# A change to a kernel

A Trainium2 kernel in Tile for eight cores. Each change is traced through the code before it is run; then its result is given, and at the end why.

## The reference

~~~python
import numpy as np
import jax
import jax.numpy as jnp
def _softmax(x, axis=-1):
    return jax.nn.softmax(x, axis=axis)
def _gelu(x):
    return jax.nn.gelu(x, approximate=True)
def _silu(x):
    return jax.nn.silu(x)
def _sigmoid(x):
    return jax.nn.sigmoid(x)
def _layernorm(x, axis=-1, eps=1e-05):
    m = jnp.mean(x, axis=axis, keepdims=True)
    v = jnp.var(x, axis=axis, keepdims=True)
    return (x - m) / jnp.sqrt(v + eps)
def _scatter_add(tgt, idx, src, axis=0):
    return tgt.at[idx].add(src)
def _segment_sum(src, seg, n):
    return jax.ops.segment_sum(src, seg, n)
kernel_name = 'mk_seq_preln_d1_jaxref_r8_f7ae14'
def setup_float32(seed: int=0):
    np.random.seed(seed)
    _w = jnp.asarray
    def _L0_attn_setup():
        import jax, jax.numpy as jnp
        import numpy as np
        DIM = 128
        HEADS = 16
        NEG = 10000000000.0
        def split_heads(v, heads):
            b, s, d = v.shape
            hd = d // heads
            v = v.reshape(b, s, hd, heads)
            return jnp.transpose(v, (0, 3, 1, 2))
        def merge_heads(v):
            b, h, s, hd = v.shape
            v = jnp.transpose(v, (0, 2, 3, 1))
            return v.reshape(b, s, h * hd)
        key = jax.random.key(0)
        kx, kq, kk, kv, ko = jax.random.split(key, 5)
        x = jax.random.normal(kx, (2, 256, DIM), dtype=jnp.float32)
        qw = 0.05 * jax.random.normal(kq, (DIM, DIM), dtype=jnp.float32)
        kw = 0.05 * jax.random.normal(kk, (DIM, DIM), dtype=jnp.float32)
        vw = 0.05 * jax.random.normal(kv, (DIM, DIM), dtype=jnp.float32)
        ow = 0.05 * jax.random.normal(ko, (DIM, DIM), dtype=jnp.float32)
        return {'x': x, 'qw': qw, 'kw': kw, 'vw': vw, 'ow': ow}
    _L0_attn_in = _L0_attn_setup()
    def _L0_ffn_setup():
        import jax, jax.numpy as jnp
        import numpy as np
        D_MODEL, D_FF, N_EXPERTS, TOP_K = (128, 512, 8, 2)
        B, S = (2, 256)
        key = jax.random.key(0)
        ks = jax.random.split(key, 7)
        scale = 0.02
        return {'x': jax.random.normal(ks[0], (B, S, D_MODEL), dtype=jnp.float32), 'W1': jax.random.normal(ks[1], (N_EXPERTS, D_MODEL, D_FF), dtype=jnp.float32) * scale, 'b1': jnp.zeros((N_EXPERTS, D_FF), dtype=jnp.float32), 'W2': jax.random.normal(ks[2], (N_EXPERTS, D_FF, D_MODEL), dtype=jnp.float32) * scale, 'b2': jnp.zeros((N_EXPERTS, D_MODEL), dtype=jnp.float32), 'Wg': jax.random.normal(ks[3], (D_MODEL, N_EXPERTS), dtype=jnp.float32) * scale, 'bg': jnp.zeros((N_EXPERTS,), dtype=jnp.float32)}
    _L0_ffn_in = _L0_ffn_setup()
    _d = {'L0_attn_x': _L0_attn_in['x'], 'L0_attn_qw': _L0_attn_in['qw'], 'L0_attn_kw': _L0_attn_in['kw'], 'L0_attn_vw': _L0_attn_in['vw'], 'L0_attn_ow': _L0_attn_in['ow'], 'L0_ffn_W1': _L0_ffn_in['W1'], 'L0_ffn_b1': _L0_ffn_in['b1'], 'L0_ffn_W2': _L0_ffn_in['W2'], 'L0_ffn_b2': _L0_ffn_in['b2'], 'L0_ffn_Wg': _L0_ffn_in['Wg'], 'L0_ffn_bg': _L0_ffn_in['bg']}
    _x0 = _d['L0_attn_x']
    _d['L0_attn_x'] = jax.random.normal(jax.random.fold_in(jax.random.key(0), 1), (4, 512, 128), dtype=_x0.dtype)
    del _x0
    return _d
def reference_float32(L0_attn_x, L0_attn_qw, L0_attn_kw, L0_attn_vw, L0_attn_ow, L0_ffn_W1, L0_ffn_b1, L0_ffn_W2, L0_ffn_b2, L0_ffn_Wg, L0_ffn_bg):
    def _L0_attn_ref(x, qw, kw, vw, ow):
        import jax, jax.numpy as jnp
        import numpy as np
        DIM = 128
        HEADS = 16
        NEG = 10000000000.0
        def split_heads(v, heads):
            b, s, d = v.shape
            hd = d // heads
            v = v.reshape(b, s, hd, heads)
            return jnp.transpose(v, (0, 3, 1, 2))
        def merge_heads(v):
            b, h, s, hd = v.shape
            v = jnp.transpose(v, (0, 2, 3, 1))
            return v.reshape(b, s, h * hd)
        b, s, d = x.shape
        Q = split_heads(x @ qw, HEADS)
        K = split_heads(x @ kw, HEADS)
        V = split_heads(x @ vw, HEADS)
        score = jnp.einsum('bhqd,bhkd->bhqk', Q, K) / jnp.sqrt(jnp.float32(d))
        causal = jnp.tril(jnp.ones((1, 1, s, s), dtype=score.dtype))
        score = score - NEG * (1.0 - causal)
        weights = jax.nn.softmax(score, axis=-1)
        attn = jnp.einsum('bhqk,bhkd->bhqd', weights, V)
        return merge_heads(attn) @ ow
    def _L0_ffn_ref(x, W1, b1, W2, b2, Wg, bg):
        import jax, jax.numpy as jnp
        import numpy as np
        D_MODEL, D_FF, N_EXPERTS, TOP_K = (128, 512, 8, 2)
        B, S = (2, 256)
        Bx, Sx, d = x.shape
        E = W1.shape[0]
        logits = jnp.einsum('bsd,de->bse', x, Wg) + bg
        topk_scores, topk_idx = jax.lax.top_k(logits, TOP_K)
        topk_scores = jax.nn.softmax(topk_scores, axis=-1)
        tokens = x.reshape(-1, d)
        idx_flat = topk_idx.reshape(-1, TOP_K)
        sc_flat = topk_scores.reshape(-1, TOP_K)
        comb = (jax.nn.one_hot(idx_flat, E, dtype=x.dtype) * sc_flat[..., None]).sum(axis=1)
        h = jnp.einsum('td,edf->etf', tokens, W1) + b1[:, None, :]
        even = (jnp.arange(E) % 2 == 0)[:, None, None]
        a = jnp.where(even, jax.nn.gelu(h, approximate=False), jax.nn.silu(h))
        y = jnp.einsum('etf,efd->etd', a, W2) + b2[:, None, :]
        out = jnp.einsum('te,etd->td', comb, y)
        return out.reshape(Bx, Sx, d)
    x = L0_attn_x
    x = x + _L0_attn_ref(_layernorm(x, axis=-1), L0_attn_qw, L0_attn_kw, L0_attn_vw, L0_attn_ow)
    x = x + _L0_ffn_ref(_layernorm(x, axis=-1), L0_ffn_W1, L0_ffn_b1, L0_ffn_W2, L0_ffn_b2, L0_ffn_Wg, L0_ffn_bg)
    return x
_drawn_inputs = setup_float32
def setup_float32(seed=0):
    import zlib
    import numpy as np
    out = dict(_drawn_inputs(seed))
    spreads = {'L0_ffn_b1': (0.0, 0.461), 'L0_ffn_b2': (0.0, 0.1), 'L0_ffn_bg': (0.0, 0.1)}
    factors = {'L0_attn_qw': 8.0, 'L0_attn_kw': 8.0}
    for name, (base, spread) in spreads.items():
        noise = np.random.default_rng([zlib.crc32(name.encode()), seed]).standard_normal(out[name].shape)
        drawn = base * np.exp(spread * noise) if base else spread * noise
        out[name] = jnp.asarray(drawn.astype(out[name].dtype))
    for name, factor in factors.items():
        out[name] = (out[name] * factor).astype(out[name].dtype)
    return out
def setup_inputs():
    return {k: jnp.asarray(v).astype(jnp.bfloat16) for k, v in setup_float32(0).items()}
def reference(**inputs):
    out = reference_float32(**{k: v.astype(jnp.float32) for k, v in inputs.items()})
    return jax.tree.map(lambda v: v.astype(jnp.bfloat16), out)
~~~

## The kernel

This version passes the check below.

~~~python
import contextlib
import numpy as np
import ml_dtypes
import concourse.bass as bass
from concourse import mybir
from concourse.libnrt import (
    PhysicalAddress,
    get_dma_mask_from_physical,
    logical_to_physical_core_id,
)
BF = mybir.dt.bfloat16
F32 = mybir.dt.float32
AF = mybir.ActivationFunctionType
OP = mybir.AluOpType
ET = mybir.EngineType
H, HD, E = 16, 8, 8
EPS = 1e-5
def bc(ap, dim, n):
    shape = list(ap.shape)
    shape[dim] = n
    return ap.broadcast_to(shape)
def input_shard_spec():
    return {"L0_attn_x": (("core_a", "core_b"), None, None)}
def _masks():
    m = np.zeros((2, 128, 64), dtype=np.float32)
    pk = np.arange(64)[:, None]
    pq = np.arange(64)[None, :]
    for own in range(2):
        for kp in range(2):
            keep = (2 * pk + kp) <= (2 * pq + own)
            m[own, kp * 64 : (kp + 1) * 64] = np.where(keep, 3.0e38, 0.0)
    return m.astype(ml_dtypes.bfloat16)
def _masks_q():
    m = np.zeros((2, 128, 2, 128), dtype=np.float32)
    pq = np.arange(128)[:, None]
    for own in range(2):
        for b in range(2):
            for kp in range(2):
                keep = 2 * (64 * b + np.arange(64)[None, :]) + kp <= 2 * pq + own
                m[own, :, b, kp * 64 : (kp + 1) * 64] = np.where(keep, 3.0e38, -3.0e38)
    return m.astype(ml_dtypes.bfloat16)
LO, HI = 1.0e-30, 1.0e30
def _head_mask():
    s = 1.0 / np.sqrt(np.float32(128.0))
    r = np.arange(128)
    m = np.zeros((128, 4), dtype=np.float32)
    m[r, (r % 32) // 8] = s
    return m
def kernel(tc, ins, outs):
    nc = tc.nc
    x = ins["L0_attn_x"]
    out = outs[0]
    mask_d = nc.inline_tensor(_masks(), name="mask_c")
    maskq_d = nc.inline_tensor(_masks_q(), name="maskq_c")
    ident_d = nc.inline_tensor(np.eye(128, dtype=np.float32).astype(ml_dtypes.bfloat16), name="ident_c")
    cst = np.zeros((128, 24), dtype=np.float32)
    cst[:, 0:8] = -np.arange(8, dtype=np.float32) * 2.0 ** -21
    cst[:, 8:16] = np.where(np.arange(8) % 2 == 0, 1.0, 0.5)
    cst[:, 16:20] = _head_mask()
    cst[0:8, 20] = np.where(np.arange(8) % 2 == 0, 1.0, 2.0)
    cst_d = nc.inline_tensor(cst, name="const_c")
    zero_d = nc.inline_tensor(np.zeros((1, 4104), dtype=ml_dtypes.bfloat16), name="zero_c")
    with contextlib.ExitStack() as es:
        sb = es.enter_context(tc.sbuf_pool(name="sb", bufs=1))
        ps = es.enter_context(tc.psum_pool(name="ps", bufs=3))
        pm = es.enter_context(tc.psum_pool(name="pm", bufs=2))
        _body(tc, nc, ins, x, out, (mask_d, maskq_d), ident_d, cst_d, zero_d, es, sb, ps, pm)
def _body(tc, nc, ins, x, out, masks_d, ident_d, cst_d, zero_d, es, sb, ps, pm):
    es.enter_context(tc.manual_schedule(engines={ET.PE, ET.Activation, ET.DVE, ET.Pool, ET.SP}))
    mask_d, maskq_d = masks_d
    V_, S_, G_, T_, Y_ = nc.vector, nc.scalar, nc.gpsimd, nc.tensor, nc.sync
    turn = [0]
    def stile(shape, dt, name):
        turn[0] += 1
        return ps.tile(shape, dt, name=name, offset=4096 * ((turn[0] - 1) % 3), bufs=1)
    x_all = [sb.tile([128, 2, 128], BF, name=f"x_all{j}") for j in range(2)]
    xv = x[0].rearrange("(j p r) d -> j p r d", j=2, p=128, r=2)
    wk = sb.tile([128, 128], BF, name="wk")
    wq = sb.tile([128, 128], BF, name="wq")
    wv = sb.tile([128, 128], BF, name="wv")
    wo = sb.tile([128, 128], BF, name="wo")
    ident = sb.tile([128, 128], BF, name="ident")
    cg = sb.tile([128, 24], F32, name="cg")
    mask = sb.tile([128, 64], BF, name="mask")
    maskq = sb.tile([128, 256], BF, name="maskq")
    x_own = sb.tile([128, 2, 128], BF, name="x_own")
    w1 = sb.tile([128, E, 512], BF, name="w1")
    w1b = sb.tile([128, E, 512], BF, name="w1b")
    wg = sb.tile([128, 8], BF, name="wg")
    wgb = sb.tile([128, 8], BF, name="wgb")
    w2 = sb.tile([128, E, 4, 128], BF, name="w2")
    b2 = sb.tile([128, E, 128], BF, name="b2")
    b2e = sb.tile([8, 128], BF, name="b2e")
    b2o = sb.tile([128, 128], BF, name="b2o")
    b2x = sb.tile([128, 4, 128], BF, name="b2x")
    w1v = ins["L0_ffn_W1"][:, :, :].rearrange("e d f -> d e f")
    hm = cg[:, 16:20]
    Y_.dma_start(out=x_all[0][:], in_=xv[0])
    S_.dma_start(out=x_all[1][:], in_=xv[1])
    G_.dma_start(out=ident[:], in_=ident_d[:])
    Y_.dma_start(out=wk[:], in_=ins["L0_attn_kw"][:, :])
    S_.dma_start(out=wq[:], in_=ins["L0_attn_qw"][:, :])
    G_.dma_start(out=cg[:], in_=cst_d[:])
    S_.preload_act_table_set("natural_log_exp_and_others")
    par64 = (T_.partition_id() % 2) * 64
    Y_.dma_start(out=wv[:], in_=ins["L0_attn_vw"][:, :])
    G_.dma_start(out=wg[1:128, :], in_=ins["L0_ffn_Wg"][1:128, :])
    G_.dma_start(out=wg[0:1, :], in_=ins["L0_ffn_bg"][:].rearrange("(o e) -> o e", o=1))
    G_.memset(wgb[0:1, :], 0.0)
    G_.dma_start(out=wgb[1:128, :], in_=bc(ins["L0_ffn_Wg"][0:1, :], 0, 127))
    par_s = Y_.partition_id() % 2
    Y_.dma_start(out=mask[:], in_=mask_d[bass.ds(par_s, 1)].rearrange("o p q -> (o p) q"))
    xo = x[0].rearrange("(j p r) d -> r p j d", j=2, p=128, r=2)
    def big(hlf):
        e4 = slice(1 - hlf, 8, 2)
        Y_.dma_start(out=w1[1:128, e4, :], in_=w1v[1:128, e4, :])
        Y_.dma_start(out=w1b[1:128, e4, :], in_=bc(w1v[0:1, e4, :], 0, 127))
    def late_loads():
        Y_.dma_start(out=b2[0:1], in_=ins["L0_ffn_b2"][:, :].rearrange("(o e) d -> o e d", o=1))
        Y_.dma_start(out=w1[0:1, :, :], in_=ins["L0_ffn_b1"][:, :].rearrange("(o e) f -> o e f", o=1))
        Y_.dma_start(out=w1b[0:1, :, :], in_=zero_d[:, 0:4096].rearrange("o (e f) -> o e f", e=8))
        big(0)
        Y_.dma_start(out=b2e[:], in_=ins["L0_ffn_b2"][:, :])
        Y_.dma_start(out=x_own[:], in_=xo[bass.ds(par_s, 1)].rearrange("o p j d -> (o p) j d"))
        Y_.dma_start(out=wo[:], in_=ins["L0_attn_ow"][:, :])
        big(1)
        Y_.dma_start(out=w2[:], in_=ins["L0_ffn_W2"][:, :, :].rearrange("e (p f) d -> p e f d", f=4))
        Y_.dma_start(out=maskq[:], in_=maskq_d[bass.ds(par_s, 1)].rearrange("o q b k -> (o q) (b k)"))
    warm = sb.tile([128, 512], BF, name="warm")
    KT = sb.tile([128, 4, 128], BF, name="KT")
    combb = sb.tile([128, 128], BF, name="combb")
    V = sb.tile([128, 4, H, 9], BF, name="V")
    P0 = [sb.tile([128, 4, 256], BF, name=f"P0_{r}") for r in range(4)]
    P1 = [sb.tile([128, 2, 512], BF, name=f"P1_{r}") for r in range(8)]
    G = sb.tile([128, 4, 2, 2, 128], BF, name="G")
    xn2 = [sb.tile([128, 128], BF, name=f"xn2_{j}") for j in range(2)]
    ones = sb.tile([128, 1], BF, name="ones")
    epsc = sb.tile([128, 1], F32, name="epsc")
    mh = sb.tile([128, 1], F32, name="mh")
    V_.memset(warm[:], 0.0)
    V_.memset(epsc[:], EPS)
    V_.memset(mh[:], -0.5)
    wps = stile([128, 2, 512], F32, "wps")
    def dummy(n, cols=512):
        for _ in range(n):
            T_.matmul(wps[:, 0, 0:cols], warm[:, 0:128], warm[:, 0:cols], start=True, stop=True)
    dummy(5)
    for t in P0 + P1:
        V_.memset(t[:, :, 0:64], 0.0)
    V_.memset(V[:, :, :, 8:9], 1.0)
    for j in range(2):
        V_.memset(xn2[j][:, 0:1], 1.0)
    V_.memset(b2[:], 0.0)
    V_.memset(ones[:], 1.0)
    late_loads()
    xT = sb.tile([128, 4, 128], BF, name="xT")
    Qx = [sb.tile([128, 4, 128], BF, name=f"Qx{j}") for j in range(2)]
    wq_p = sb.tile([128, 128], BF, name="wqp")
    wk_p = sb.tile([128, 128], BF, name="wkp")
    wv_p = wv[:].rearrange("k (d h) -> k h d", h=H)
    mv = [sb.tile([128, 2, 2], F32, name=f"mv{j}") for j in range(2)]
    rs = [sb.tile([128, 2, 1], F32, name=f"rs{j}") for j in range(2)]
    xn = [sb.tile([128, 2, 128], BF, name=f"xn{j}") for j in range(2)]
    def stats(j):
        st = sb.tile([128, 2, 6], F32, name=f"st{j}")
        for r in range(2):
            V_.bn_stats(st[:, r, :], x_all[j][:, r, :])
        for r in range(2):
            V_.bn_aggr(mv[j][:, r, :], st[:, r, :])
        for r in (slice(0, 1), slice(1, 2)) if j == 0 else (slice(0, 2),):
            S_.activation(rs[j][:, r], mv[j][:, r, 1:2], AF.Ln, bias=epsc[:], scale=1.0)
        for r in (slice(0, 1), slice(1, 2)) if j == 0 else (slice(0, 2),):
            S_.activation(rs[j][:, r], rs[j][:, r], AF.Exp, scale=-0.5)
    def norm(j, r, eng=V_):
        eng.tensor_scalar(xn[j][:, r, :], x_all[j][:, r, :], mv[j][:, r, 0:1], rs[j][:, r, :], OP.subtract, OP.mult)
    def trans(j):
        pt_ = stile([128, 2048], BF, "pt")
        pt = pt_[:, 0:256].rearrange("p (r q) -> p r q", r=2)
        for r in range(2):
            T_.transpose(pt[:, r, :], xn[j][:, r, :], ident[:])
        return pt
    def xt_evac(j, pt):
        V_.tensor_copy(
            xT[:, 2 * j : 2 * j + 2, :].rearrange("d b (r q) -> d r b q", r=2),
            pt.rearrange("d r (b q) -> d r b q", b=2),
        )
    def kq_mm(j):
        if j == 0:
            pq = pm.tile([128, 512], F32, name="pq", tag="m")[:]
            pk = pm.tile([128, 512], F32, name="pk", tag="m")[:]
        else:
            pkq = pm.tile([128, 512], F32, name="pkq", tag="m")
            pk, pq = pkq[:, 0:256], pkq[:, 256:384]
        T_.matmul(pq[:, 0:128], wq_p[:], xT[:, 2 * j : 2 * j + 2, bass.ds(par64, 64)])
        T_.matmul(pk[:, 0:256], wk_p[:], xT[:, 2 * j : 2 * j + 2, :])
        return pk, pq
    def k_evac(eng, j, pk):
        eng(KT[:, 2 * j : 2 * j + 2, :], pk[:, 0:256].rearrange("p (b k) -> p b k", b=2))
    def q_evac(j, pq, i0, n):
        V_.tensor_tensor(
            Qx[j][:, i0 : i0 + n, :],
            bc(pq[:, 0:128].unsqueeze(1), 1, n),
            bc(hm[:, i0 : i0 + n].unsqueeze(2), 2, 128),
            OP.mult,
        )
    def v_mm(j):
        pv = pm.tile([128, 2, 128], F32, name="pv", tag="m")
        for b in range(2):
            T_.matmul(pv[:, b, :], xT[:, 2 * j + b, :], wv_p)
        return pv
    def v_evac(j, pv):
        V_.tensor_copy(
            V[:, 2 * j : 2 * j + 2, :, 0:8].rearrange("k b h d -> k (b h) d"),
            pv[:].rearrange("k b (h d) -> k (b h) d", d=8),
        )
    attn = [sb.tile([128, 128], BF, name=f"attn{j}") for j in range(2)]
    rounds = [(0, gp, ip) for ip in range(2) for gp in range(2)] + [(1, gp, i) for i in range(4) for gp in range(2)]
    O = [None, None]
    m1 = mask[:].unsqueeze(1)
    def S1(dst, g, i, j, blk, q0):
        T_.matmul(
            dst,
            KT[32 * g : 32 * g + 32, blk, :],
            Qx[j][32 * g : 32 * g + 32, i, q0:128],
            start=True,
            stop=True,
            skip_group_check=True,
        )
    def S(r):
        j, _, ip = rounds[r]
        s = [stile([128, 2, 512], F32, "s") for _ in range(2)]
        if j == 0:
            for i2 in range(2):
                for blk, c0, q0, n in ((0, 64, 0, 128), (1, 0, 64, 64)):
                    for g in range(4):
                        c = 192 * i2 + c0
                        S1(s[g // 2][:, g % 2, c : c + n], g, 2 * ip + i2, 0, blk, q0)
        else:
            for blk, c0, q0, n in ((3, 0, 64, 64), (2, 64, 0, 128), (0, 192, 0, 128), (1, 320, 0, 128)):
                for g in range(4):
                    S1(s[g // 2][:, g % 2, c0 : c0 + n], g, ip, 1, blk, q0)
        return s
    def ex(r, s):
        j = rounds[r][0]
        if j == 0:
            S_.activation(
                P0[r][:].rearrange("k (g i) c -> k g i c", g=2)[:, :, :, 64:256],
                s[:, :, 0:384].rearrange("k g (i c) -> k g i c", i=2),
                AF.Exp,
            )
        else:
            S_.activation(P1[r - 4][:, :, 64:512], s[:, :, 0:448], AF.Exp)
    def mk(r):
        t, n = (P0[r], 4) if r < 4 else (P1[r - 4], 2)
        dv = t[:, :, 64:192].rearrange("k h (s q) -> k h s q", s=2)
        V_.tensor_tensor(dv, dv, bc(bc(m1.unsqueeze(1), 1, n), 2, 2), OP.min)
    def PV(r):
        j, gp, ip = rounds[r]
        if O[j] is None:
            O[j] = pm.tile([128, H, 9], F32, name="O", tag="m")
        if j == 0:
            todo = [((2 * gp + gg) * 4 + 2 * ip + i2, P0[r][:, gg * 2 + i2, :], ((0, 128), (1, 0)))
                    for gg in range(2) for i2 in range(2)]
        else:
            todo = [((2 * gp + gg) * 4 + ip, P1[r - 4][:, gg, :], ((0, 256), (1, 384), (2, 128), (3, 0)))
                    for gg in range(2)]
        for hh, p, blks in todo:
            for n, (blk, c) in enumerate(blks):
                T_.matmul(O[j][:, hh, :], p[:, c : c + 128], V[:, blk, hh, :],
                          start=(n == 0), stop=(n == len(blks) - 1))
    rc = [sb.tile([128, H, 1], F32, name=f"rc{j}") for j in range(2)]
    def fin_a(j):
        V_.reciprocal(rc[j][:], O[j][:, :, 8:9])
    def fin_b(j):
        V_.tensor_tensor(
            attn[j][:].rearrange("q (d h) -> q h d", h=H), O[j][:, :, 0:8], bc(rc[j][:], 2, 8), OP.mult
        )
    x1 = [sb.tile([128, 128], F32, name=f"x1_{j}") for j in range(2)]
    xn2T = [sb.tile([128, 128], BF, name=f"xn2T{j}") for j in range(2)]
    comb = [sb.tile([128, 8], F32, name=f"comb{j}") for j in range(2)]
    atS = [sb.tile([128, 128], BF, name=f"atS{j}") for j in range(2)]
    mv2 = [sb.tile([128, 2], F32, name=f"mv2{j}") for j in range(2)]
    rs2 = [sb.tile([128, 1], F32, name=f"rs2{j}") for j in range(2)]
    def small(j, shape, dt, name):
        return pm.tile(shape, dt, name=name, tag="m")
    def mid_t(j):
        at = small(j, [128, 128], BF, "at")
        T_.transpose(at[:], attn[j][:], ident[:])
        return lambda: V_.tensor_copy(atS[j][:], at[:])
    pos = [None, None]
    def mid_p(j):
        pos[j] = small(j, [128, 160], F32, "po")
        T_.matmul(pos[j][:, 0:128], atS[j][:], wo[:])
    def mid_o(j):
        po = pos[j][:, 0:128]
        V_.tensor_tensor(x1[j][:], po, x_own[:, j, :], OP.add)
        st = sb.tile([128, 6], F32, name=f"st2{j}")
        V_.bn_stats(st[:], x1[j][:])
        V_.bn_aggr(mv2[j][:], st[:])
        V_.tensor_scalar(rs2[j][:], mv2[j][:, 1:2], EPS, None, OP.add)
        if not j:
            mid_r(j)
    def mid_r(j):
        G_.tensor_tensor(rs2[j][:], rs2[j][:], mh[:], OP.pow)
    def mid_n(j):
        V_.tensor_scalar(xn2[j][:, 1:128], x1[j][:, 1:128], mv2[j][:, 0:1], rs2[j][:], OP.subtract, OP.mult)
    xts = [None, None]
    def mid_xt(j):
        xts[j] = small(j, [128, 128], BF, "xt")
        T_.transpose(xts[j][:], xn2[j][:], ident[:])
    def mid_xe(j):
        V_.tensor_copy(xn2T[j][:], xts[j][:])
    def mid_x(j):
        mid_xt(j)
        mid_xe(j)
    L = [sb.tile([128, 8], F32, name=f"L{j}") for j in range(2)]
    t8 = [sb.tile([128, 8], F32, name=f"t8{j}") for j in range(2)]
    gb = [sb.tile([128, 1], F32, name=f"gb{j}") for j in range(2)]
    th = [sb.tile([128, 8], F32, name=f"th{j}") for j in range(2)]
    gps = [None, None]
    def gate_mm(j):
        gps[j] = small(j, [128, 40], F32, "gp")
        T_.matmul(gps[j][:, 0:8], xn2T[j][:], wg[:])
    def gate_l(j):
        V_.tensor_tensor(L[j][:], gps[j][:, 0:8], cg[:, 0:8], OP.add)
    def gate_a(j):
        V_.max(t8[j][:], L[j][:])
        G_.tensor_scalar(gb[j][:], t8[j][:, 0:1], t8[j][:, 1:2], -0.5, OP.add, OP.mult)
    def gate_t(j):
        S_.activation(th[j][:], L[j][:], AF.Tanh, bias=gb[j][:], scale=1.0)
    cT = sb.tile([128, 128], BF, name="cT")
    cmb = [sb.tile([128, 8], F32, name=f"cm{j}") for j in range(2)]
    def gate_c(j, doubled):
        c = cmb[j]
        G_.tensor_scalar(c[:], L[j][:], t8[j][:, 1:2], 0.5, OP.is_ge, OP.mult)
        if doubled:
            G_.tensor_tensor(c[:], c[:], cg[:, 8:16], OP.mult)
    def gate_u(j):
        u = sb.tile([128, 8], F32, name=f"cu{j}")
        G_.tensor_scalar(u[:], th[j][:], 1.0, None, OP.add)
        G_.tensor_tensor(comb[j][:], u[:], cmb[j][:], OP.mult)
        if j:
            G_.tensor_tensor(combb[:, 0:8], u[:], cmb[j][:], OP.mult)
    def gate_b(j, doubled):
        gate_c(j, doubled)
        gate_u(j)
    ok = [sb.tile([128, 2, H], BF, name=f"ok{j}") for j in range(2)]
    okc = sb.tile([128, 2 * H], BF, name="okc")
    cnt = sb.tile([1, 1], mybir.dt.int32, name="cnt")
    def ok_rows(j):
        r = rc[j][:].rearrange("q h o -> q (h o)")
        G_.tensor_scalar(ok[j][:, 0], r, 1.0 / HI, None, OP.is_gt)
        G_.tensor_scalar(ok[j][:, 1], r, 1.0 / LO, None, OP.is_lt)
        G_.tensor_tensor(okc[:, j * H : (j + 1) * H], ok[j][:, 0], ok[j][:, 1], OP.mult)
    def ok_count(dst):
        T_.matmul(dst, ones[:], okc[:], start=True, stop=True, skip_group_check=True)
    def ok_sum(dst):
        with nc.allow_low_precision(reason="a count of at most 4096"):
            V_.reduce_sum(out=cnt[:], in_=dst, axis=mybir.AxisListType.X)
    def load_ok(engines):
        return nc.values_load(
            cnt[0:1, 0:1], engines=engines, skip_runtime_bounds_check_because="it is only compared, never an address"
        )
    def attn_max(j):
        O[j] = pm.tile([128, H, 9], F32, name="O", tag="m")
        nb = 2 + 2 * j
        for hh in range(H):
            g, i = hh // 4, hh % 4
            sq = stile([128, 2, 512], F32, "sq")[:, 0, 0 : nb * 128]
            T_.matmul(sq, Qx[j][32 * g : 32 * g + 32, i, :], KT[32 * g : 32 * g + 32, 0:nb, :])
            sm = sb.tile([128, 512], F32, name="sm", tag="sm", bufs=2)[:, 0 : nb * 128]
            n0 = 256 * j
            if j:
                V_.tensor_copy(sm[:, 0:n0], sq[:, 0:n0])
            V_.tensor_tensor(sm[:, n0 : n0 + 256], sq[:, n0 : n0 + 256], maskq[:], OP.min)
            mx = sb.tile([128, 1], F32, name="mx", tag="mx", bufs=2)
            V_.reduce_max(out=mx[:], in_=sm, axis=mybir.AxisListType.X)
            V_.tensor_scalar(mx[:], mx[:], -1.0, None, OP.mult)
            pr = sb.tile([128, 512], BF, name="pr", tag="pr", bufs=2)
            S_.activation(pr[:, 0 : nb * 128], sm, AF.Exp, bias=mx[:])
            pT = stile([128, 2048], BF, "pT")
            for b in range(nb):
                T_.transpose(pT[:, b * 128 : (b + 1) * 128], pr[:, b * 128 : (b + 1) * 128], ident[:])
            pS = sb.tile([128, 512], BF, name="pS", tag="pS", bufs=2)
            V_.tensor_copy(pS[:, 0 : nb * 128], pT[:, 0 : nb * 128])
            for b in range(nb):
                T_.matmul(O[j][:, hh, :], pS[:, b * 128 : (b + 1) * 128], V[:, b, hh, :],
                          start=(b == 0), stop=(b == nb - 1))
    res = [sb.tile([128, 128], BF, name=f"res{j}") for j in range(2)]
    def h_new():
        return stile([128, 2, 4, 128], F32, "h")
    def h1_mm(j, h, ei, e):
        for f in range(4):
            T_.matmul(h[:, ei, f, :], w1[:, e, f::4], xn2T[j][:])
    def h_mm(j, es_):
        h = h_new()
        for ei, e in enumerate(es_):
            h1_mm(j, h, ei, e)
        return h
    def gelu(h, k, n):
        a = sb.tile([128, n, 4, 128], BF, name="ag", tag=f"ag{n}", bufs=6)
        S_.activation(a[:], h[:, k : k + n], AF.Gelu)
        return a
    def silu_t(h):
        a = sb.tile([128, 2, 4, 128], BF, name="at", tag="at", bufs=2)
        S_.activation(a[:], h[:], AF.Silu)
        return a
    def tanh(h, k):
        t = sb.tile([128, 4, 128], BF, name="t", tag="t", bufs=4)
        S_.activation(t[:], h[:, k], AF.Tanh, scale=0.5)
        return t
    def silu(t, h, k):
        a = sb.tile([128, 4, 128], BF, name="as", tag="as", bufs=8)
        V_.scalar_tensor_tensor(a[:], t[:], 1.0, h[:, k], OP.add, OP.mult)
        return a
    def y_new(bank=None):
        if bank is None:
            return pm.tile([128, 4, 128], F32, name="y", tag="m")
        return ps.tile([128, 4, 128], F32, name="yb", offset=2048 * bank, bufs=1)
    def y_bank(j, es_, doubled=False, bank=None, bias=True):
        y = y_new(bank)
        if bias:
            y_b2(j, y, es_, 0, doubled)
        return y
    def y_b2(j, y, es_, k, doubled=False):
        n = len(es_)
        b = b2x[:, es_[0] // 2 : es_[0] // 2 + n, :] if doubled else b2[:, es_[0] : es_[-1] + 1 : 2, :]
        T_.matmul(y[:, k : k + n, :], xn2T[j][:], b, start=True, stop=False, skip_group_check=True)
    def y_mm(y, a, e, start=False):
        for f in range(4):
            T_.matmul(y, a[:, f, :], w2[:, e, f, :], start=(start and f == 0), stop=(f == 3), skip_group_check=True)
    def y_acc(j, y, k, e, src, dst):
        if src is None:
            V_.tensor_scalar(dst[:], y[:, k, :], comb[j][:, e : e + 1], None, OP.mult)
        else:
            V_.scalar_tensor_tensor(dst[:], y[:, k, :], comb[j][:, e : e + 1], src[:], OP.mult, OP.add)
    prods = []
    def y_prod(j, y, es_):
        p = sb.tile([128, 4, 128], F32, name=f"p{len(prods)}")
        st = es_[1] - es_[0]
        cm = comb[j][:, es_[0] : es_[-1] + 1 : st]
        V_.tensor_tensor(p[:], y[:], bc(cm.unsqueeze(2), 2, 128), OP.mult)
        prods.append(p)
        return p
    def y_prod_act(j, y, es_):
        p = sb.tile([128, 4, 128], F32, name=f"p{len(prods)}")
        for k, e in enumerate(es_):
            S_.activation(p[:, k], y[:, k], AF.Copy, scale=comb[j][:, e : e + 1])
        prods.append(p)
        return p
    def p0_add(a, b):
        G_.tensor_tensor(a, a, b, OP.add)
    def wsub(e, eng=G_):
        eng.tensor_tensor(w1[:, e, :], w1[:, e, :], w1b[:, e, :], OP.subtract)
    stats(0)
    G_.tensor_copy(wk_p[:].rearrange("k (h d) -> k h d", h=H), wk[:].rearrange("k (d h) -> k h d", h=H))
    G_.tensor_copy(wq_p[:].rearrange("k (h d) -> k h d", h=H), wq[:].rearrange("k (d h) -> k h d", h=H))
    G_.memset(G[:], 0.0)
    G_.memset(b2x[:], 0.0)
    G_.memset(b2o[:], 0.0)
    G_.memset(combb[:], 0.0)
    cc = es.enter_context(tc.collective(replica_groups=[list(range(8))], shared_outs=[G[:]], sems=2))
    G_.tensor_tensor(wg[:], wg[:], wgb[:], OP.subtract)
    for e in (1, 3, 5):
        wsub(e)
    stats(1)
    norm(0, 0)
    norm(0, 1)
    pt0 = [pm.tile([128, 1024], BF, name="pt0", tag="m")[:, 0:128], stile([128, 2048], BF, "pt0")[:, 0:128]]
    for r in range(2):
        T_.transpose(pt0[r], xn[0][:, r, :], ident[:])
    norm(1, 0)
    for r, copy in ((0, S_.copy), (1, V_.tensor_copy)):
        copy(xT[:, 0:2, 64 * r : 64 * r + 64], pt0[r].rearrange("d (b q) -> d b q", b=2))
    dummy(1)
    pk0, pq0 = kq_mm(0)
    norm(1, 1)
    k_evac(S_.copy, 0, pk0)
    q_evac(0, pq0, 0, 1)
    q_evac(0, pq0, 1, 1)
    pt1 = trans(1)
    s = {}
    s[0], s[1] = S(0)
    xt_evac(1, pt1)
    pv0 = v_mm(0)
    q_evac(0, pq0, 2, 2)
    ex(0, s[0])
    v_evac(0, pv0)
    pk1, pq1 = kq_mm(1)
    mk(0)
    ex(1, s[1])
    s[2], s[3] = S(2)
    PV(0)
    k_evac(V_.tensor_copy, 1, pk1)
    q_evac(1, pq1, 0, 2)
    mk(1)
    ex(2, s[2])
    ex(3, s[3])
    s[4], s[5] = S(4)
    PV(1)
    mk(2)
    PV(2)
    q_evac(1, pq1, 2, 2)
    mk(3)
    pv1 = v_mm(1)
    PV(3)
    v_evac(1, pv1)
    fin_a(0)
    fin_b(0)
    ex(4, s[4])
    mk(4)
    ex(5, s[5])
    s[6], s[7] = S(6)
    e_at = mid_t(0)
    PV(4)
    e_at()
    mk(5)
    ex(6, s[6])
    mk(6)
    mid_p(0)
    s[8], s[9] = S(8)
    PV(5)
    mid_o(0)
    wsub(7)
    wsub(0)
    wsub(2)
    ok_rows(0)
    ex(7, s[7])
    PV(6)
    mk(7)
    ex(8, s[8])
    s[10], s[11] = S(10)
    PV(7)
    mk(8)
    mid_n(0)
    ex(9, s[9])
    mid_xt(0)
    mk(9)
    V_.tensor_scalar(b2o[0:8], b2e[:], cg[0:8, 20:21], None, OP.mult)
    PV(8)
    mid_xe(0)
    gate_mm(0)
    hA = h_new()
    h1_mm(0, hA, 0, 1)
    PV(9)
    h1_mm(0, hA, 1, 3)
    ex(10, s[10])
    mk(10)
    PV(10)
    wsub(4, V_)
    ex(11, s[11])
    mk(11)
    PV(11)
    wsub(6, V_)
    hB = h_mm(0, (5, 7))
    fin_a(1)
    gate_l(0)
    fin_b(1)
    gate_a(0)
    ok_rows(1)
    a13 = silu_t(hA)
    e_at = mid_t(1)
    hC = h_new()
    h1_mm(0, hC, 0, 0)
    e_at()
    a57 = silu_t(hB)
    gate_t(0)
    gate_c(0, False)
    mid_p(1)
    h1_mm(0, hC, 1, 2)
    y0a = y_bank(0, (1, 3, 5, 7))
    y_mm(y0a[:, 0], a13[:, 0], 1)
    y_mm(y0a[:, 1], a13[:, 1], 3)
    mid_o(1)
    mid_r(1)
    gate_u(0)
    hD = h_mm(0, (4, 6))
    a0 = gelu(hC, 0, 1)
    a2 = gelu(hC, 1, 1)
    y_mm(y0a[:, 2], a57[:, 0], 5)
    y_mm(y0a[:, 3], a57[:, 1], 7)
    mid_n(1)
    a46 = gelu(hD, 0, 2)
    mid_x(1)
    p0a = y_prod(0, y0a, (1, 3, 5, 7))
    def h1(e, bank):
        h = ps.tile([128, 1, 4, 128], F32, name=f"h{e}", offset=2048 * bank, bufs=1)
        h1_mm(1, h, 0, e)
        return h
    p0b = sb.tile([128, 4, 128], F32, name="p0b")
    def prod2(y, k, e0):
        cm = comb[0][:, e0 : e0 + 3 : 2]
        V_.tensor_tensor(p0b[:, k : k + 2], y[:, k : k + 2], bc(cm.unsqueeze(2), 2, 128), OP.mult)
    def y_pair(y, e0):
        p = sb.tile([128, 2, 128], BF, name=f"pp{e0}")
        cm = comb[1][:, e0 : e0 + 3 : 2]
        V_.tensor_tensor(p[:], y[:, 0:2], bc(cm.unsqueeze(2), 2, 128), OP.mult)
        return p
    def y_one(y, e, eng):
        p = sb.tile([128, 1, 128], BF, name=f"po{e}")
        c = comb[1][:, e : e + 1]
        if eng is S_:
            S_.activation(p[:, 0], y, AF.Copy, scale=c)
        else:
            V_.tensor_scalar(p[:, 0], y, c, None, OP.mult)
        return p
    h = {}
    y0b = y_bank(0, (0, 2, 4, 6), bank=3)
    y_mm(y0b[:, 0], a0[:, 0], 0)
    h[1] = h1(1, 2)
    h[3] = h1(3, 4)
    gate_mm(1)
    ok_count(gps[1][0:1, 8:40])
    t1 = tanh(h[1], 0)
    gate_l(1)
    y_mm(y0b[:, 1], a2[:, 0], 2)
    h[5] = h1(5, 5)
    h[7] = h1(7, 0)
    p0_add(p0a[:, 0:2], p0a[:, 2:4])
    gate_a(1)
    ok_sum(gps[1][0:1, 8:40])
    prod2(y0b, 0, 0)
    gate_c(1, True)
    t3 = tanh(h[3], 0)
    gate_t(1)
    a1 = silu(t1, h[1], 0)
    t5 = tanh(h[5], 0)
    t7 = tanh(h[7], 0)
    p0_add(p0a[:, 0], x1[0][:])
    gate_u(1)
    p0_add(p0a[:, 0:2], p0b[:, 0:2])
    h[0] = h1(0, 1)
    y_mm(y0b[:, 2], a46[:, 0], 4)
    y_mm(y0b[:, 3], a46[:, 1], 6)
    a3 = silu(t3, h[3], 0)
    prod2(y0b, 2, 4)
    p0_add(p0a[:, 0:2], p0b[:, 2:4])
    G_.tensor_tensor(res[0][:], p0a[:, 0], p0a[:, 1], OP.add)
    h[2] = h1(2, 2)
    a5 = silu(t5, h[5], 0)
    g0 = gelu(h[0], 0, 1)
    y13 = y_bank(1, (1, 3), bias=False)
    y_mm(y13[:, 0], a1, 1, True)
    h[4] = h1(4, 4)
    y_mm(y13[:, 1], a3, 3, True)
    h[6] = h1(6, 3)
    R = small(1, [128, 512], F32, "R")
    def r_sum(p, first, last):
        m = p.shape[1]
        for n in range(m):
            T_.matmul(R[:, 0:128], ident[:], p[:, n], start=(first and n == 0), stop=(last and n == m - 1),
                      skip_group_check=True)
    T_.matmul(R[:, 128:256], combb[:], ident[:], start=True, stop=True, skip_group_check=True)
    a7 = silu(t7, h[7], 0)
    g2 = gelu(h[2], 0, 1)
    g4 = gelu(h[4], 0, 1)
    g6 = gelu(h[6], 0, 1)
    p13 = y_pair(y13, 1)
    V_.tensor_copy(cT[:], R[:, 128:256])
    y02 = y_bank(1, (0, 2), bank=1, bias=False)
    y5 = y_bank(1, (5,), bank=5, bias=False)
    y7 = y_bank(1, (7,), bank=0, bias=False)
    y_mm(y02[:, 0], g0[:, 0], 0, True)
    y_mm(y5[:, 0], a5, 5, True)
    y_mm(y02[:, 1], g2[:, 0], 2, True)
    y_mm(y7[:, 0], a7, 7, True)
    p02 = y_pair(y02, 0)
    p5 = y_one(y5[:, 0], 5, V_)
    p7 = y_one(y7[:, 0], 7, S_)
    y4 = y_bank(1, (4,), bank=2, bias=False)
    y_mm(y4[:, 0], g4[:, 0], 4, True)
    y6 = y_bank(1, (6,), bank=4, bias=False)
    y_mm(y6[:, 0], g6[:, 0], 6, True)
    p4 = y_one(y4[:, 0], 4, S_)
    r_sum(p13, True, False)
    T_.matmul(R[:, 0:128], cT[:], b2o[:], start=False, stop=False, skip_group_check=True)
    r_sum(p02, False, False)
    r_sum(p7, False, False)
    r_sum(p5, False, False)
    r_sum(p4, False, True)
    cA = sb.tile([128, 128], F32, name="cA")
    n_ok = load_ok([ET.PE, ET.Activation, ET.DVE, ET.Pool])
    y_acc(1, y6, 0, 6, x1[1], cA)
    V_.tensor_tensor(res[1][:], R[:, 0:128], cA[:], OP.add)
    with tc.If(n_ok < 4096, preferred_fallthrough_block=False):
        wf = small(0, [128, 512], F32, "wf")
        for _ in range(12):
            T_.matmul(wf[:], warm[:, 0:128], warm[:])
        V_.tensor_scalar(b2x[0:1], b2[0:1, 1::2, :], 2.0, None, OP.mult)
        for j in range(2):
            attn_max(j)
            fin_a(j)
            fin_b(j)
        for j in range(2):
            mid_t(j)()
            mid_p(j)
            mid_o(j)
            if j:
                mid_r(j)
            mid_n(j)
            mid_x(j)
            gate_mm(j)
            gate_l(j)
            gate_a(j)
            gate_t(j)
            gate_b(j, True)
            acc = x1[j]
            for ep in range(4):
                es_ = (ep // 2 * 4 + ep % 2, ep // 2 * 4 + ep % 2 + 2)
                h = h_mm(j, es_)
                if es_[0] % 2:
                    a = [silu(tanh(h, k), h, k)[:] for k in range(2)]
                else:
                    ag = gelu(h, 0, 2)
                    a = [ag[:, k] for k in range(2)]
                y = y_bank(j, es_, es_[0] % 2 == 1)
                for k in range(2):
                    y_mm(y[:, k], a[k], es_[k])
                for k in range(2):
                    d = sb.tile([128, 128], F32, name="fa", tag="fa", bufs=3)
                    y_acc(j, y, k, es_[k], acc, d)
                    acc = d
            G_.tensor_copy(res[j][:], acc[:])
    for arm in tc.SwitchCoreId([ET.Pool], n=512):
        rank = arm.logical % 8
        tgt = logical_to_physical_core_id(arm.logical - rank, arm.node_id_4, trn_type="TRN2")
        dmask = get_dma_mask_from_physical(arm.pa.phys, tgt)
        engs = [k for k in range(16) if dmask >> k & 1][:8]
        dmask = sum(1 << k for k in engs)
        pa = PhysicalAddress.from_phys(tgt, node_id=arm.node_id_4)
        for j in range(2):
            cc.remote_dma(
                G[:, rank // 2, j, rank % 2, :],
                res[j][:],
                remote_sem=cc.sems[j],
                pid=pa.pnc,
                routing_id=pa.rid,
                dma_engine_mask=dmask,
            )
        if rank == 0:
            for j in range(2):
                cc.wait_inc(cc.sems[j], 64, acquire=[G[:, :, j, :, :]])
    ov = out[:, :, :].rearrange("b (j p r) d -> j p b r d", j=2, p=128, r=2)
    for j in range(2):
        Y_.dma_start(out=ov[j], in_=G[:, :, j, :, :])
~~~

## The check

Each version is built for the chip and then run in the instruction-level simulator with its race detector on. The run must end, and the outputs must be finite and agree with the reference within bounds. A version can fail by a data race, a semaphore race, a deadlock, NaN or inf, wrong values, a read of memory that it has not written, or a refusal by the build. The simulator fills memory that was never written with NaN and refuses most reads of bytes that still belong to an earlier tile. Tile gives a tile its slot at its first write; tiles of one tag take their slots in the order in which the code first writes them, while other ready work may be reordered; a deadlock over slots is found when the kernel is built.

## Change 1, to the kernel above

~~~diff
--- before.py
+++ after.py
@@ -29,15 +29,27 @@
         for kp in range(2):
             keep = (2 * pk + kp) <= (2 * pq + own)
             m[own, kp * 64 : (kp + 1) * 64] = np.where(keep, 3.0e38, 0.0)
-    return m.astype(ml_dtypes.bfloat16)
+    return m
+def _masks_1():
+    m = np.zeros((2, 128, 3, 32), dtype=np.float32)
+    row = np.arange(128)[:, None]
+    pk, kp = row // 64 * 32 + row % 32, row // 32 % 2
+    pq = np.arange(32)[None, :]
+    for own in range(2):
+        up = np.where(2 * pk + kp <= 2 * (32 + pq) + own, 3.0e38, 0.0)
+        lo = np.where(2 * (row % 32) + kp <= 2 * pq + own, 3.0e38, 0.0)
+        m[own, :, 0], m[own, :, 1], m[own, :, 2] = up, up, lo
+    return np.concatenate([_masks(), m.reshape(2, 128, 96)], axis=2).astype(ml_dtypes.bfloat16)
 def _masks_q():
-    m = np.zeros((2, 128, 2, 128), dtype=np.float32)
+    m = np.zeros((2, 128, 2, 2, 128), dtype=np.float32)
     pq = np.arange(128)[:, None]
+    k = np.arange(128)[None, :]
+    order = ((k % 64, k // 64), (k // 64 * 32 + k % 32, k // 32 % 2))
     for own in range(2):
-        for b in range(2):
-            for kp in range(2):
-                keep = 2 * (64 * b + np.arange(64)[None, :]) + kp <= 2 * pq + own
-                m[own, :, b, kp * 64 : (kp + 1) * 64] = np.where(keep, 3.0e38, -3.0e38)
+        for j, (pk, kp) in enumerate(order):
+            for b in range(2):
+                keep = 2 * (64 * b + pk) + kp <= 2 * pq + own
+                m[own, :, j, b] = np.where(keep, 3.0e38, -3.0e38)
     return m.astype(ml_dtypes.bfloat16)
 LO, HI = 1.0e-30, 1.0e30
 def _head_mask():
@@ -50,7 +62,7 @@
     nc = tc.nc
     x = ins["L0_attn_x"]
     out = outs[0]
-    mask_d = nc.inline_tensor(_masks(), name="mask_c")
+    mask_d = nc.inline_tensor(_masks_1(), name="mask_c")
     maskq_d = nc.inline_tensor(_masks_q(), name="maskq_c")
     ident_d = nc.inline_tensor(np.eye(128, dtype=np.float32).astype(ml_dtypes.bfloat16), name="ident_c")
     cst = np.zeros((128, 24), dtype=np.float32)
@@ -81,8 +93,8 @@
     wo = sb.tile([128, 128], BF, name="wo")
     ident = sb.tile([128, 128], BF, name="ident")
     cg = sb.tile([128, 24], F32, name="cg")
-    mask = sb.tile([128, 64], BF, name="mask")
-    maskq = sb.tile([128, 256], BF, name="maskq")
+    mask = sb.tile([128, 160], BF, name="mask")
+    maskq = sb.tile([128, 2, 256], BF, name="maskq")
     x_own = sb.tile([128, 2, 128], BF, name="x_own")
     w1 = sb.tile([128, E, 512], BF, name="w1")
     w1b = sb.tile([128, E, 512], BF, name="w1b")
@@ -102,7 +114,7 @@
     S_.dma_start(out=wq[:], in_=ins["L0_attn_qw"][:, :])
     G_.dma_start(out=cg[:], in_=cst_d[:])
     S_.preload_act_table_set("natural_log_exp_and_others")
-    par64 = (T_.partition_id() % 2) * 64
+    par = T_.partition_id() % 2
     Y_.dma_start(out=wv[:], in_=ins["L0_attn_vw"][:, :])
     G_.dma_start(out=wg[1:128, :], in_=ins["L0_ffn_Wg"][1:128, :])
     G_.dma_start(out=wg[0:1, :], in_=ins["L0_ffn_bg"][:].rearrange("(o e) -> o e", o=1))
@@ -125,13 +137,16 @@
         Y_.dma_start(out=wo[:], in_=ins["L0_attn_ow"][:, :])
         big(1)
         Y_.dma_start(out=w2[:], in_=ins["L0_ffn_W2"][:, :, :].rearrange("e (p f) d -> p e f d", f=4))
-        Y_.dma_start(out=maskq[:], in_=maskq_d[bass.ds(par_s, 1)].rearrange("o q b k -> (o q) (b k)"))
+        Y_.dma_start(out=maskq[:], in_=maskq_d[bass.ds(par_s, 1)].rearrange("o q j b k -> (o q) j (b k)"))
     warm = sb.tile([128, 512], BF, name="warm")
     KT = sb.tile([128, 4, 128], BF, name="KT")
     combb = sb.tile([128, 128], BF, name="combb")
     V = sb.tile([128, 4, H, 9], BF, name="V")
     P0 = [sb.tile([128, 4, 256], BF, name=f"P0_{r}") for r in range(4)]
-    P1 = [sb.tile([128, 2, 512], BF, name=f"P1_{r}") for r in range(8)]
+    P1 = [sb.tile([128, 2, 448], BF, name=f"P1_{r}") for r in range(8)]
+    D1 = [sb.tile([128, 2, 320], BF, name=f"D1_{r}") for r in range(4)]
+    KX = sb.tile([128, 2, 2, 128], BF, name="KX")
+    VX = sb.tile([128, 4, 4, 18], BF, name="VX")
     G = sb.tile([128, 4, 2, 2, 128], BF, name="G")
     xn2 = [sb.tile([128, 128], BF, name=f"xn2_{j}") for j in range(2)]
     ones = sb.tile([128, 1], BF, name="ones")
@@ -145,8 +160,10 @@
         for _ in range(n):
             T_.matmul(wps[:, 0, 0:cols], warm[:, 0:128], warm[:, 0:cols], start=True, stop=True)
     dummy(5)
-    for t in P0 + P1:
+    for t in P0:
         V_.memset(t[:, :, 0:64], 0.0)
+    for t in P1:
+        V_.memset(t[:, :, 0:32], 0.0)
     V_.memset(V[:, :, :, 8:9], 1.0)
     for j in range(2):
         V_.memset(xn2[j][:, 0:1], 1.0)
@@ -179,10 +196,10 @@
         for r in range(2):
             T_.transpose(pt[:, r, :], xn[j][:, r, :], ident[:])
         return pt
-    def xt_evac(j, pt):
+    def xt_evac(pt):
         V_.tensor_copy(
-            xT[:, 2 * j : 2 * j + 2, :].rearrange("d b (r q) -> d r b q", r=2),
-            pt.rearrange("d r (b q) -> d r b q", b=2),
+            xT[:, 2:4, :].rearrange("d b (h r q) -> d r (b h) q", h=2, r=2),
+            pt.rearrange("d r (c q) -> d r c q", c=4),
         )
     def kq_mm(j):
         if j == 0:
@@ -191,7 +208,11 @@
         else:
             pkq = pm.tile([128, 512], F32, name="pkq", tag="m")
             pk, pq = pkq[:, 0:256], pkq[:, 256:384]
-        T_.matmul(pq[:, 0:128], wq_p[:], xT[:, 2 * j : 2 * j + 2, bass.ds(par64, 64)])
+        if j == 0:
+            own = xT[:, 0:2, bass.ds(par * 64, 64)]
+        else:
+            own = xT[:, 2:4, :].rearrange("d b (h w) -> d (b h) w", h=2)[:, :, bass.ds(par * 32, 32)]
+        T_.matmul(pq[:, 0:128], wq_p[:], own)
         T_.matmul(pk[:, 0:256], wk_p[:], xT[:, 2 * j : 2 * j + 2, :])
         return pk, pq
     def k_evac(eng, j, pk):
@@ -204,19 +225,35 @@
             OP.mult,
         )
     def v_mm(j):
-        pv = pm.tile([128, 2, 128], F32, name="pv", tag="m")
+        pv = pm.tile([128, 4, 128], F32, name="pv", tag="m")
         for b in range(2):
             T_.matmul(pv[:, b, :], xT[:, 2 * j + b, :], wv_p)
+        if j:
+            for b in range(2):
+                T_.matmul(pv[:, 2 + b, :], xT[:].rearrange("d b k -> d (b k)")[:, 128 * b + 192 : 128 * b + 320], wv_p)
         return pv
     def v_evac(j, pv):
         V_.tensor_copy(
             V[:, 2 * j : 2 * j + 2, :, 0:8].rearrange("k b h d -> k (b h) d"),
-            pv[:].rearrange("k b (h d) -> k (b h) d", d=8),
+            pv[:, 0:2, :].rearrange("k b (h d) -> k (b h) d", d=8),
         )
+        if j:
+            for n in range(2):
+                k = slice(64 * n, 64 * n + 64)
+                V_.tensor_copy(
+                    VX[k, :, :, 9 * n : 9 * n + 8],
+                    pv[k, 2 * n : 2 * n + 2, :].rearrange("k b (c n i d) -> k (b c) n i d", c=2, n=2, d=8)[:, :, n],
+                )
+    def kx():
+        for g in range(4):
+            k = slice(32 * g, 32 * g + 32)
+            V_.tensor_copy(KX[k, g // 2, :, 64 * (g % 2) : 64 * (g % 2) + 64], KT[k, 2:4, 0:64])
     attn = [sb.tile([128, 128], BF, name=f"attn{j}") for j in range(2)]
     rounds = [(0, gp, ip) for ip in range(2) for gp in range(2)] + [(1, gp, i) for i in range(4) for gp in range(2)]
     O = [None, None]
-    m1 = mask[:].unsqueeze(1)
+    m1 = mask[:, 0:64].unsqueeze(1)
+    mU = mask[:, 64:96].unsqueeze(1)
+    mBP = mask[:, 96:160].rearrange("k (s q) -> k s q", s=2).unsqueeze(1)
     def S1(dst, g, i, j, blk, q0):
         T_.matmul(
             dst,
@@ -236,9 +273,13 @@
                         c = 192 * i2 + c0
                         S1(s[g // 2][:, g % 2, c : c + n], g, 2 * ip + i2, 0, blk, q0)
         else:
-            for blk, c0, q0, n in ((3, 0, 64, 64), (2, 64, 0, 128), (0, 192, 0, 128), (1, 320, 0, 128)):
+            for blk, c0, q0, n in ((2, 0, 32, 96), (0, 96, 0, 128), (1, 224, 0, 128), (3, 352, 96, 32)):
                 for g in range(4):
                     S1(s[g // 2][:, g % 2, c0 : c0 + n], g, ip, 1, blk, q0)
+            for c in range(2):
+                for b in range(2):
+                    T_.matmul(s[c][:, b, 384:416], KX[:, c, b, :], Qx[1][:, ip, 64 * b : 64 * b + 32],
+                              start=True, stop=True, skip_group_check=True)
         return s
     def ex(r, s):
         j = rounds[r][0]
@@ -249,11 +290,20 @@
                 AF.Exp,
             )
         else:
-            S_.activation(P1[r - 4][:, :, 64:512], s[:, :, 0:448], AF.Exp)
+            S_.activation(P1[r - 4][:, :, 32:448], s[:, :, 0:416], AF.Exp)
     def mk(r):
-        t, n = (P0[r], 4) if r < 4 else (P1[r - 4], 2)
-        dv = t[:, :, 64:192].rearrange("k h (s q) -> k h s q", s=2)
-        V_.tensor_tensor(dv, dv, bc(bc(m1.unsqueeze(1), 1, n), 2, 2), OP.min)
+        if r < 4:
+            dv = P0[r][:, :, 64:192].rearrange("k h (s q) -> k h s q", s=2)
+            V_.tensor_tensor(dv, dv, bc(bc(m1.unsqueeze(1), 1, 4), 2, 2), OP.min)
+        else:
+            t, d = P1[r - 4], D1[r % 4]
+            V_.tensor_tensor(
+                d[:, :, 96:288].rearrange("k n (s q) -> k n s q", s=2)[:, :, :, 0:32],
+                t[:, :, 384:448].rearrange("k n (s q) -> k n s q", s=2),
+                bc(mBP, 1, 2),
+                OP.min,
+            )
+            V_.tensor_tensor(t[:, :, 32:64], t[:, :, 32:64], bc(mU, 1, 2), OP.min)
     def PV(r):
         j, gp, ip = rounds[r]
         if O[j] is None:
@@ -262,8 +312,19 @@
             todo = [((2 * gp + gg) * 4 + 2 * ip + i2, P0[r][:, gg * 2 + i2, :], ((0, 128), (1, 0)))
                     for gg in range(2) for i2 in range(2)]
         else:
-            todo = [((2 * gp + gg) * 4 + ip, P1[r - 4][:, gg, :], ((0, 256), (1, 384), (2, 128), (3, 0)))
-                    for gg in range(2)]
+            d = D1[r % 4]
+            todo = []
+            for gg in range(2):
+                t = P1[r - 4][:, gg]
+                for n, (blk, st) in enumerate(
+                    ((0, t[:, 128:256]), (1, t[:, 256:384]), (3, d[:, gg, 0:128]), (2, t[:, 0:128]))
+                ):
+                    hh = (2 * gp + gg) * 4 + ip
+                    T_.matmul(O[1][:, hh, :], st, V[:, blk, hh, :], start=(n == 0), stop=False, skip_group_check=True)
+            for b in range(2):
+                hh = 8 * gp + ip
+                T_.matmul(O[1][:, hh : hh + 5 : 4, :], d[:, b, 192 - 64 * b : 320 - 64 * b], VX[:, 2 * b + gp, ip, :],
+                          start=False, stop=(b == 1), skip_group_check=True)
         for hh, p, blks in todo:
             for n, (blk, c) in enumerate(blks):
                 T_.matmul(O[j][:, hh, :], p[:, c : c + 128], V[:, blk, hh, :],
@@ -372,7 +433,7 @@
             n0 = 256 * j
             if j:
                 V_.tensor_copy(sm[:, 0:n0], sq[:, 0:n0])
-            V_.tensor_tensor(sm[:, n0 : n0 + 256], sq[:, n0 : n0 + 256], maskq[:], OP.min)
+            V_.tensor_tensor(sm[:, n0 : n0 + 256], sq[:, n0 : n0 + 256], maskq[:, j], OP.min)
             mx = sb.tile([128, 1], F32, name="mx", tag="mx", bufs=2)
             V_.reduce_max(out=mx[:], in_=sm, axis=mybir.AxisListType.X)
             V_.tensor_scalar(mx[:], mx[:], -1.0, None, OP.mult)
@@ -455,7 +516,13 @@
     stats(0)
     G_.tensor_copy(wk_p[:].rearrange("k (h d) -> k h d", h=H), wk[:].rearrange("k (d h) -> k h d", h=H))
     G_.tensor_copy(wq_p[:].rearrange("k (h d) -> k h d", h=H), wq[:].rearrange("k (d h) -> k h d", h=H))
+    G_.memset(KX[:], 0.0)
     G_.memset(G[:], 0.0)
+    G_.memset(VX[:], 0.0)
+    G_.memset(VX[0:64, :, :, 8:9], 1.0)
+    G_.memset(VX[64:128, :, :, 17:18], 1.0)
+    for t in D1:
+        G_.memset(t[:], 0.0)
     G_.memset(b2x[:], 0.0)
     G_.memset(b2o[:], 0.0)
     G_.memset(combb[:], 0.0)
@@ -481,7 +548,7 @@
     pt1 = trans(1)
     s = {}
     s[0], s[1] = S(0)
-    xt_evac(1, pt1)
+    xt_evac(pt1)
     pv0 = v_mm(0)
     q_evac(0, pq0, 2, 2)
     ex(0, s[0])
@@ -493,6 +560,7 @@
     PV(0)
     k_evac(V_.tensor_copy, 1, pk1)
     q_evac(1, pq1, 0, 2)
+    kx()
     mk(1)
     ex(2, s[2])
     ex(3, s[3])
~~~

### Trace

1. The hunks, in order.
 - `_masks` returns float32. `_masks_1` appends 96 columns (up, up, lo). `_masks_q` gains a j axis.
 - `mask` becomes [128,160] and `maskq` [128,2,256], with their DMAs. `par64` becomes `par`.
 - `P1` narrows to 448 columns. `D1` (4 tiles), `KX` and `VX` are new. The `P1` memset covers 0:32.
 - `xt_evac` and the j=1 query slice use 32-wide halves.
 - `v_mm` and `v_evac` fill four 128-column slices of `pv` and build `VX`. `kx` builds `KX`.
 - `S`, `ex`, `mk` and `PV` change for j=1, with paired-head matmuls into `O[1]`.
 - `attn_max` takes `maskq[:, j]`. Pool gains memsets, and `kx()` is called before `mk(1)`.

2. Is the j=1 token order consistent? `xt_evac` writes "d b (h r q)", so row 0..127 of blocks 2 and 3 is h=row//64, r=row//32%2, q=row%32. `_masks_1` has `row // 64 * 32 + row % 32` and `row // 32 % 2`, which agree. Queries take `bass.ds(par * 32, 32)` out of four 64-wide groups, giving 4×32 = 128 queries in pair order. `_masks_q` for j=1 uses the same decomposition, so the fallback's mask fits too.

3. Do the score columns match? Block 2 with q0=32 fills 0:96, block 0 fills 96:224, block 1 fills 224:352, and block 3 with q0=96 fills 352:384. Each width equals 128-q0. The extra matmul fills 384:416, and `ex` reads 0:416 only, so no unwritten column is read. The 512-column row is one 2 KiB bank and each output stays within it.

4. Does the packed `KX` product mix heads? `kx` puts group g on rows 32g, slot g//2, columns 64*(g%2); the rest stays zero from `G_.memset(KX[:], 0.0)`. Output row 64n+m thus sees only group 2c+n, and `Qx` already isolates head ip. The second index of `s[c]` is here the block b, not the head. `mk` copies t[:, n, 416:448] to d[:, n, 192:224] with the lo mask, which depends on row%64 only. Consistent.

5. Are the stationaries in `PV` right? d[:, gg, 0:128] has data at 96:128, which are queries 96..127 of block 3. For b=0, d[:, 0, 192:320] puts the data on queries 0..31; for b=1, d[:, 1, 128:256] puts it on 64..95. `G_.memset(t[:], 0.0)` over `D1` covers the remaining columns, 288:320 included. Reuse of `D1[r % 4]` at r=8 overwrites the same columns after PV(4); Tile tracks the tile.

6. Is `VX` right? Rows 64..127 for n=1 come from flat columns 128b+192 to 128b+320, whose upper half starts at 128b+256, the first 64 keys of block 2+b. Head = c*8+n*4+i, and `O[1][:, hh : hh + 5 : 4, :]` with hh=8*gp+ip picks hh and hh+4, 2×9 = 18 columns. At most hh=11 and 15. The ones at 8:9 and 17:18 fall on the matching halves. Each copy keeps its partitions. `pv` is 4×128×4 = 2048 bytes, one bank.

7. Space: `D1` adds 5120 bytes, `KX` 1024, `VX` 576, `maskq` 512, `mask` 192, and `P1` gives back 2048. Growth is about 5.4 KB per partition; the large printed tiles are 8 KiB each and few, far from the limit.

8. Does the accumulation in `PV` survive its start flags? The line is `start=(n == 0), stop=False, skip_group_check=True`, in a loop over gg. `O[1]` is [128,16,9] F32, 576 bytes, so all heads share one bank. For PV(4), gp=0 and ip=0:
 - gg=0, head 0: blocks 0, 1, 3, 2. The first starts; columns 0..8 then have their bits set and hold the sum.
 - gg=1, head 4: its block 0 matmul also has start=True. The Trainium skill's PSUM page states that a first_mm clears the written bits, not the data, over the whole 2 KiB bank on the quadrants written. Head 0's bits become clear while its group is still open.
 - b=0: one matmul with start=False covers heads 0 and 4. Head 4's bits are set, so it adds. Head 0's bits are clear, so it overwrites the four-block sum.
 - b=1: both bits set, both add.
The same page names this: the first group's next matmul without first_mm overwrites its partial sum. `skip_group_check=True` removes the group check here.

9. A middle and the last trip: PV(7) has gp=1, ip=1; heads 9 and 13, and head 9 is lost. PV(11) has ip=3; heads 11 and 15, and head 11 is lost. Eight heads of j=1 keep only the two diagonal pieces. The old j=1 loop finished each head before the next start, so its clears hurt nothing.

10. What remains in head 0? For queries 0..31 and 64..95 there are positive partial sums. For queries 32..63 and 96..127 every stationary column of both b matmuls is zero, so all nine columns are exactly 0. `fin_a(1)` takes `V_.reciprocal(rc[j][:], O[j][:, :, 8:9])` of 0, which is inf; `fin_b(1)` multiplies 0 by inf, giving NaN in `attn[1]`. It reaches `atS[1]`, `x1[1]` and `res[1]`.

11. Does the fallback hide this? `ok_rows(1)` tests rc < 1/LO, and inf fails it, so the count drops below 4096 and `tc.If` recomputes both tiles with `attn_max`. Its operands, by steps 2 and 6, are sound, so the final output could be finite. The inf and the NaN have nevertheless arisen on the way, in `rc[1]` and `attn[1]`, before the branch. Whether the run stops on them is not printed.

12. Remaining places. `kx()` precedes S(4), and `v_evac(1)` precedes PV(4). The Pool memsets of `D1` and `VX` feed tracked tiles. No semaphore or collective line is altered. These close.

13. Forecast: the overwrite of step 8 happens on every schedule, since the matmuls run in program order on the PE, and a zero denominator follows for 64 queries of eight heads. Inf and NaN on the way are the first symptom. The one escape is the fallback masking them.

Verdict before the run: it produces NaN or inf (chance of passing: 23 in 100).

### Result

The version produced NaN or inf.

~~~text
concourse.bass_interp.WorkerFailure: Worker process crashed during simulation: 1 (exit code 1), 2 (exit code 1), 3 (exit code 1), 4 (exit code 1), 5 (exit code 1), 6 (exit code 1), 7 (exit code 1), 8 (exit code 1)
Worker 1 raised bass_rust.NonfiniteError: rc1_222 has 4096 nonfinite elements, 25%
(The other workers' errors are in this exception's `raised`, and on stderr.)
~~~

## Trying a fix

Step 8 found it. The 4096 nonfinite elements of rc1_222 are step 10's zero denominators: 8 heads by 64 queries by the 8 columns of `bc(rc[j][:], 2, 8)` in `fin_b(1)`, 25% of 16384. Each round of `PV` for j=1 needs one start, on its first matmul, while both heads stay open.

~~~diff
--- before.py
+++ after.py
@@ -321,5 +321,6 @@
                 ):
                     hh = (2 * gp + gg) * 4 + ip
-                    T_.matmul(O[1][:, hh, :], st, V[:, blk, hh, :], start=(n == 0), stop=False, skip_group_check=True)
+                    T_.matmul(O[1][:, hh, :], st, V[:, blk, hh, :], start=(gg == 0 and n == 0), stop=False,
+                              skip_group_check=True)
             for b in range(2):
                 hh = 8 * gp + ip
~~~

The single start clears the bank's bits, so the second head's first matmul overwrites its own nine columns and sets them; both paired matmuls then add to both heads. Heads of earlier rounds are complete and keep their data. No tile or space changes. The layouts, masks and `VX` columns recount correctly. The remaining risk is a value or ordering fault that the early stop hid, which seems small. Chance of passing: 90 in 100.

The patched version passed the check.

The run confirms that one start per round cures the fault: no nonfinite value is reported and the outputs agree with the reference. The patch adds no ordering and gives up no part of the change. Both heads' matmuls, the paired product and `D1`, `KX` and `VX` stay as changed, and the j=0 loop needs no mending, since each head there ends before the next start. The patched version was not run on a chip.

## Why change 1 failed

The deciding rule is on the Trainium skill's PSUM page: a start clears the written bits, not the data, over the whole bank on the quadrants written. Before the change each head of j=1 ended before the next start, so a cleared bit was never needed again.

The chip would also overwrite these sums, but inf fails `OP.is_lt`, so the count is at most 4096−512 = 3584 and `n_ok < 4096` recomputes both tiles through `attn_max` (not run). On a chip the final output should thus be recomputed.

The trace in hindsight. Step 8 decided it, by following the bits of head 0 past head 4's start; steps 9 and 10 gave the eight heads and 64 queries. The recounts hold: head pairs 9/13 and 11/15, 18 columns, growth of 5376 bytes. The doubt left open in step 11, whether the run stops before the fallback can act, is settled: the simulator stops on the reciprocals, before it reports anything of `attn[1]`. The patched version's outputs agree with the reference, which fits steps 2 to 6. The printed result does not show whether the `tc.If` branch ran, so it does not bear out the fallback's mask in step 2.

To carry over. Check that no other start in the same bank, on a quadrant that an accumulation group uses, falls between the group's first matmul and its last. A matmul shared by several heads keeps all of their groups open until it is issued.
